# A change to a kernel

A Trainium2 kernel in raw Bass. Each change is traced through the code before it is run; then its result is given, and at the end why.

## The inputs

From the reference program:

~~~python
kernel_name = 'mk_decoder_postln_d1_seqx_r4_21fa3b'
~~~

The reference program's inputs, by name, type and shape:

~~~text
x: float32 [4, 512, 256]
ctx_1024: float32 [4, 1024, 256]
L0_attn_ln_gamma: float32 [256]
L0_attn_ln_beta: float32 [256]
L0_attn_q_gamma: float32 [64]
L0_attn_k_gamma: float32 [64]
L0_attn_w_q: float32 [256, 256]
L0_attn_w_k: float32 [256, 256]
L0_attn_w_v: float32 [256, 256]
L0_attn_w_o: float32 [256, 256]
L0_attn_b_o: float32 [256]
L0_xattn_cos: float32 [1024, 32]
L0_xattn_sin: float32 [1024, 32]
L0_xattn_ln_lat_g: float32 [256]
L0_xattn_ln_lat_b: float32 [256]
L0_xattn_ln_ctx_g: float32 [256]
L0_xattn_ln_ctx_b: float32 [256]
L0_xattn_Wq: float32 [256, 1024]
L0_xattn_Wkv: float32 [256, 2048]
L0_xattn_Wo: float32 [1024, 256]
L0_xattn_bo: float32 [256]
L0_ffn_g1: float32 [256]
L0_ffn_Wq: float32 [256, 256]
L0_ffn_Wdkv: float32 [256, 128]
L0_ffn_Wuk: float32 [128, 256]
L0_ffn_Wuv: float32 [128, 256]
L0_ffn_Wo: float32 [256, 256]
L0_ffn_g2: float32 [256]
L0_ffn_gate_w: float32 [256, 8]
L0_ffn_w1: float32 [8, 256, 512]
L0_ffn_w2: float32 [8, 512, 256]
~~~

## The kernel

This version passes the check below. Parts that the changes do not touch are left out, as marked.

~~~python
from contextlib import ExitStack
import numpy as np
import concourse.bass as bass
from concourse import mybir
ALU = mybir.AluOpType
ACT = mybir.ActivationFunctionType
AX = mybir.AxisListType
F32 = mybir.dt.float32
F32R = mybir.dt.float32r
I32 = mybir.dt.int32
BF16 = mybir.dt.bfloat16
P = 128
B, S, D = 4, 512, 256
KD = D // P
TB = S // P
NT = B * TB
UP = 32
RSQRT_MAGIC = 0x5F3759DF
def as32(ap):
    return ap.bitcast(F32)
class Chain:
    def __init__(self, eng, sem):
        self.eng, self.sem, self.n, self.base = eng, sem, 0, 0
    def start(self, base):
        self.n, self.base = 0, base
    def step(self, ins):
        self.n += 1
        ins.then_inc(self.sem, 1)
        self.eng.wait_ge(self.sem, UP + self.base + self.n)
# ... lines 30 to 33 left out
    for _ in range(steps):
# ... lines 35 to 47 left out
class Scope:
    def __init__(self, nc, ctx, tag, sems):
        self.nc, self.ctx, self.tag, self.sems = nc, ctx, tag, sems
    def sb(self, name, shape, dt=F32):
        return self.ctx.enter_context(self.nc.sbuf_tensor(f"{self.tag}_{name}", shape, dt))
    def ps(self, name, shape, dt=F32):
        return self.ctx.enter_context(self.nc.psum_tensor(f"{self.tag}_{name}", shape, dt))
    def sem(self, name):
        return self.sems.of[f"{self.tag}_{name}"]
    def dma_sem(self, name):
        return self.ctx.enter_context(self.nc.semaphore(f"{self.tag}_{name}"))
# ... lines 59 to 65 left out
        last = nc.vector.bn_stats(st[:, i, :], x)
    ch.step(last)
    nc.vector.memset(tmp[:, 0:1], 0.0)
    for i, _ in enumerate(tiles):
        last = nc.vector.bn_aggr(mv[:, i, :], st[:, i, :])
# ... lines 71 to 93 left out
AG = 2 * AH
SA_SEMS = ("split_done", "dve_steps", "xn_ready", "xs_ready", "tp_full", "tp_free_act", "tp_free_dve", "qkv_full",
           "qkv_free", "stacked", "s_full", "max_ready", "exp_ready", "norm_ready", "av_done", "o_free", "y_full",
           "y_added", "v_ready", "later_split", "w_high")
def self_attention(nc, sems, X, ident, later, ctx_dram, w_kv, w_q, x_dram, ln_g, ln_b, q_g, k_g, wqT, wkT, wvT, woT, b_o):
    with ExitStack() as ctx:
        sc = Scope(nc, ctx, "sa", sems)
        w_hi = sc.sb("w_hi", [P, KD, 3 * D], F32R)
        w_lo = sc.sb("w_lo", [P, KD, 3 * D], F32R)
        wo = sc.sb("wo", [P, KD, D])
        g_in = sc.sb("g_in", [P, KD])
# ... lines 105 to 109 left out
        rstd = sc.sb("rstd", [P, NT])
        tmp = sc.sb("tmp", [P, TB * AG])
        xn = sc.sb("xn", [P, TB, D])
        xT = sc.sb("xT", [P, KD, S])
# ... lines 114 to 127 left out
        w_st = prob[:, 0:3, :].rearrange("p a n -> p (a n)").rearrange("p (k n) -> p k n", k=KD)
# ... lines 129 to 135 left out
        loaded, x0_loaded, x_loaded, later_loaded = sc.dma_sem("loaded"), sc.dma_sem("x0_loaded"), sc.dma_sem("x_loaded"), sc.dma_sem("later_loaded")
        later_split = sc.sem("later_split")
        w_high, split_done = sc.sem("w_high"), sc.sem("split_done")
        dve_steps = sc.sem("dve_steps")
        xn_ready, xs_ready = sc.sem("xn_ready"), sc.sem("xs_ready")
        tp_full, tp_free_act, tp_free_dve = sc.sem("tp_full"), sc.sem("tp_free_act"), sc.sem("tp_free_dve")
# ... lines 142 to 145 left out
        y_full, y_added, v_ready = sc.sem("y_full"), sc.sem("y_added"), sc.sem("v_ready")
        N_ST = 3 * AH
        UN = AH * TB
# ... lines 149 to 153 left out
        first = Fills([f for u in sorted(next_fills) for f in next_fills[u]])
        steady = Fills([f for u in range(UN + 3) for f in turns.get(u, []) + next_fills.get(u, [])])
        final = Fills([f for u in range(UN + 3) for f in turns.get(u, [])])
# ... lines 157 to 159 left out
        START = (first, 0, 0, 0)
        block = ctx.enter_context(nc.Block())
        @block.sync
        def _(sp):
# ... lines 164 to 176 left out
            for n in range(3):
                if n > 0:
                    sp.wait_ge(later_split, UP + 2 * n)
                if n < KD:
                    for j in range(2):
                        rows = w_kv[n * P:(n + 1) * P, j * XH * XD:(j + 1) * XH * XD]
# ... lines 183 to 202 left out
        def _(pe):
            def fill(c, f):
# ... lines 205 to 231 left out
            def qkv(i, b):
# ... lines 233 to 235 left out
                for out, c0, n in ((p_qk, 0, 2 * D), (p_v, 2 * D, D)):
                    steps = [(x, w, k) for x, w in ((xh, w_hi), (xh, w_lo), (xl, w_hi)) for k in range(KD)]
# ... lines 238 to 512 left out
XH, XD = 16, 64
# ... lines 514 to 518 left out
XA_SEMS = ("dve_steps", "normed", "ln_normed", "xs_ready", "ls_ready", "bg_full", "bg_act", "rot_ready",
# ... lines 520 to 524 left out
        sc = Scope(nc, ctx, "xw", sems)
# ... lines 526 to 530 left out
def cross_attention(nc, sems, X, ident, weights, ctx_dram, cos, sin, lat_g, lat_b, ctx_g, ctx_b, w_o, b_o):
    with ExitStack() as ctx:
        sc = Scope(nc, ctx, "xa", sems)
        wq, wkv_hi, wkv_lo, cx = weights.wq, weights.wkv_hi, weights.wkv_lo, weights.cx
        wo = sc.sb("wo", [P, XP, D])
        g_in = sc.sb("g_in", [P, 2, KD])
# ... lines 537 to 540 left out
        ones = sc.sb("ones", [P, XD])
        NL = max(CT + TB, NT)
        st = sc.sb("st", [P, NL, 6])
        mv = sc.sb("mv", [P, NL, 2])
        rstd = sc.sb("rstd", [P, NL])
        tmp = sc.sb("tmp", [P, NL])
# ... lines 547 to 559 left out
        spread = sc.sb("spread", [P, 2 * S // P])
# ... lines 561 to 592 left out
        order = [(0, f) for f in FIRST] + [x for b in range(B) for u in range(NU) for x in fills_at(b, u)]
# ... lines 594 to 605 left out
        def slot(b, k):
# ... lines 607 to 663 left out
        def _(pe):
            pe.wait_ge(m["pool_steps"], UP + 1)
            def product(out, x, w, halves):
                steps = [(x[i], w[j], k) for i, j in halves for k in range(KD)]
# ... lines 668 to 709 left out
            def scores(b, u):
# ... lines 711 to 714 left out
                for j in range(2):
                    rows = slice(j * XD, (j + 1) * XD)
# ... lines 717 to 853 left out
        def _(dve):
# ... lines 855 to 908 left out
                nc.vector.tensor_tensor(cT_lo[:, :, :], cT[:, :, :], as32(cT_hi[:, :, :]), ALU.subtract).then_inc(m["xs_ready"], 1)
# ... lines 910 to 916 left out
                nc.vector.tensor_tensor(x, p_sum[:, :].rearrange("p (a d) -> p a d", d=D), x, ALU.add).then_inc(m["y_added"], 1)
# ... lines 918 to 926 left out
            def chunk(b, u):
# ... lines 928 to 933 left out
                if c >= 1:
                    if c == 1:
                        dve.wait_ge(m["sum_full"], UP + g - 1)
                        first = ex[:, (u - 1) % 4, :, :]
                    else:
                        dve.wait_ge(m["added"], UP + g * (PC - 1) + c - 1)
                        first = acc[:, p % 2, :, :]
# ... lines 941 to 996 left out
            ch.step(nc.vector.reciprocal(rcp[:, :], p_sum[:, :]))
            divide(b, k)
            for h in range(TB // 2):
                dve.wait_ge(m["y_full"], UP + 2 * b + h + 1)
                t = b * TB + 2 * h
                x = X[:, t:t + 2, :]
                nc.vector.tensor_tensor(x, p_s[:, h, :, 0:D], x, ALU.add).then_inc(m["y_added"], 1)
# ... lines 1004 to 1007 left out
LAT = 128
LP = LH // 2
LG = LH // 4
MASKED = -1e30
KEPT = TB * (TB + 1) // 2 * P
FIRST = [i * (i + 1) // 2 * P for i in range(TB)]
# ... lines 1014 to 1024 stand in the diff
        w_lo = sc.sb("w_lo", [P, KD, D + LAT], F32R)
        u_hi = sc.sb("u_hi", [P, 2 * D], F32R)
        u_lo = sc.sb("u_lo", [P, 2 * D], F32R)
        wo = sc.sb("wo", [P, KD, D])
        g_in = sc.sb("g_in", [P, KD])
        st = sc.sb("st", [P, NT, 6])
        mv = sc.sb("mv", [P, NT, 2])
        rstd = sc.sb("rstd", [P, NT])
        tmp = sc.sb("tmp", [P, NT])
        xn = sc.sb("xn", [P, TB, D])
        xT = sc.sb("xT", [P, KD, S])
        xh = sc.sb("xh", [P, KD, S], F32R)
        xl = sc.sb("xl", [P, KD, S], F32R)
        cT = xT[:, 0, :]
        ch_ = sc.sb("ch", [P, S], F32R)
# ... lines 1040 to 1042 left out
        v_next = xn
# ... lines 1044 to 1049 left out
        nmx = sc.sb("nmx", [P, LH, TB])
        rc = sc.sb("rc", [P, TB, 4])
        prob = sc.sb("prob", [P, NB_P, KEPT])
        pT0 = sc.sb("pT0", [P, 4, 3, S])
        w_st = flat(pT0[:, 0, :, :])[:, 0:KD * (D + LAT)].rearrange("p (k n) -> p k n", k=KD)
        u_st = pT0[:, 1, 0, :]
        pT = [big[:, 0:4 * 3 * S].rearrange("p (h t n) -> p h t n", h=4, t=3), pT0[:, :, :, :]]
# ... lines 1057 to 1062 stand in the diff
        p_s = sc.ps("p_s", [P, NB_S, S])
        p_o = sc.ps("p_o", [P, S])
        m = {n: sc.sem(n) for n in LA_SEMS} | {n: sc.dma_sem(n) for n in LA_DMA_SEMS}
        BANKS = [[(3, 0)], [(2, P), (0, 0)], [(1, 0)]]
        PROJ = [("C", 0), ("Q", 0), ("Q", 1)] + [("KV", i) for i in range(TB)]
        NPJ = len(PROJ)
# ... lines 1069 to 1077 left out
        BANK = {more: {f: i % NB_S for i, f in enumerate(USERS[more])} for more in (False, True)}
        BANK["first"] = {f: i % NB_S for i, f in enumerate(PROJ)}
        assert len(USERS[True]) % NB_S == 0
        turned_rows = [("T", kk) for kk in range(KD)]
        turned_stacks = [("ST", a) for a in range(2 * LP)]
        NORM_AT = {LAG + 9: 0, LAG + 13: 1}
        def fills(more):
            items = []
            for s in range(LH + LAG):
# ... lines 1087 to 1090 left out
                if s in NORM_AT:
                    items += [("N", NORM_AT[s])]
            items += (turned_stacks[0:LP] if more else []) + [("N", 2), ("N", 3)] + (turned_stacks[LP:] if more else [])
            return Fills(items + [("O", 0), ("O", 1)], ("N",))
        first, steady, final = Fills(turned_rows + turned_stacks), fills(True), fills(False)
        def counts(b, more):
            p = steady if more else final
            return p, first.count + b * steady.count, first.act[-1] + b * steady.act[-1], first.dve[-1] + b * steady.dve[-1]
        START = (first, 0, 0, 0)
# ... lines 1100 to 1104 left out
        def _(sp):
            sp.dma_start(w_st[:, :, 0:D], w_q.rearrange("(k p) n -> p k n", p=P)).then_inc(m["loaded"], 16)
            sp.dma_start(w_st[:, :, D:D + LAT], w_dkv.rearrange("(k p) n -> p k n", p=P)).then_inc(m["loaded"], 16)
            sp.dma_start(u_st[:, 0:D], w_uk).then_inc(m["loaded"], 16)
            sp.dma_start(u_st[:, D:2 * D], w_uv).then_inc(m["loaded"], 16)
            with nc.allow_non_contiguous_dma("small vector"):
                sp.dma_start(g_in[:, :], g_dram.rearrange("(k p) -> p k", p=P)).then_inc(m["loaded"], 16)
# ... lines 1112 to 1119 stand in the diff
            nc.gpsimd.memset(v[:, :, :, LD + 1:32], 0.0).then_inc(m["pool_steps"], 1)
            nc.gpsimd.memset(as32(qT[:, :, :]), 0.0).then_inc(m["pool_steps"], 1)
            nc.gpsimd.memset(mask_b[:, :], 0.0).then_inc(m["pool_steps"], 1)
            nc.gpsimd.memset(ident_b[:, :], 0.0).then_inc(m["pool_steps"], 1)
            pool.wait_ge(m["pool_steps"], UP + 5)
            nc.gpsimd.affine_select(out=mask_b[:, :], in_=mask_b[:, :], compare_op=ALU.is_ge, fill=MASKED, base=0,
                                    pattern=[[-1, P]], channel_multiplier=1).then_inc(m["pool_steps"], 1)
            nc.gpsimd.affine_select(out=ident_b[:, :], in_=ident_b[:, :], compare_op=ALU.not_equal, fill=1.0, base=0,
                                    pattern=[[-1, P]], channel_multiplier=1).then_inc(m["pool_steps"], 1)
        @block.tensor
        def _(pe):
            def fill(c, f):
                plan, _, act0, dve0 = c
                n = plan.no[f]
                pe.wait_ge(m["tp_free_act"], UP + act0 + plan.act[max(n - 1, 0)])
                pe.wait_ge(m["tp_free_dve"], UP + dve0 + plan.dve[max(n - 1, 0)])
                return p_tp[:, n % 2, :]
            def emptied(c, f):
                plan, _, act0, dve0 = c
                n = plan.no[f]
                pe.wait_ge(m["tp_free_act"], UP + act0 + plan.act[n + 1])
                pe.wait_ge(m["tp_free_dve"], UP + dve0 + plan.dve[n + 1])
            def turn_rows(c, f, b):
                if f[1] == 0:
                    pe.wait_ge(m["xn_ready"], UP + b + 1)
                bank = fill(c, f)
                for i in range(TB):
                    last = nc.tensor.transpose(bank[:, i * P:(i + 1) * P], xn[:, i, f[1] * P:(f[1] + 1) * P], ident[:, :])
                last.then_inc(m["tp_full"], 1)
            def turn_stack(c, f, b):
# ... lines 1150 to 1155 left out
                last.then_inc(m["tp_full"], 1)
            def project(f, b, bank):
                out = p_s[:, bank, :]
                steps = [(x, w, kk) for x, w in ((xh, w_hi), (xh, w_lo), (xl, w_hi)) for kk in range(KD)]
                if f[0] == "C":
                    pe.wait_ge(m["xs_ready"], UP + b + 1)
# ... lines 1162 to 1176 left out
            def turn_sums(c, g, b):
# ... lines 1178 to 1181 left out
                last.then_inc(m["tp_full"], 1)
            def turn_normed(c, k, b):
                emptied(c, ("N", LG - 1))
                bank = fill(c, ("O", k))
                rows = on[:, :, :, :, :].rearrange("p i g a d -> p i (g a d)")
# ... lines 1187 to 1189 left out
            def attention(b, more):
                c = counts(b, more)
                users = USERS[more]
                def take(f):
                    n = users.index(f)
                    if n >= NB_S:
                        before = users[n - NB_S]
# ... lines 1197 to 1285 left out
        def _(act):
# ... lines 1287 to 1297 left out
            def rows_out(c, b):
                plan, fills0, _, _ = c
                act.wait_ge(m["tp_full"], UP + fills0 + plan.no[("T", 0)] + 1)
                nc.scalar.activation(xT[:, 0, :], p_tp[:, 0, :], ACT.Identity, scale=g_in[:, 0:1]).then_inc(m["tp_free_act"], 1)
# ... lines 1302 to 1376 left out
        def _(dve):
# ... lines 1378 to 1384 left out
            def rows(b):
# ... lines 1386 to 1389 left out
            def rows_out(c):
                plan, fills0, _, _ = c
                dve.wait_ge(m["tp_full"], UP + fills0 + plan.no[("T", 1)] + 1)
                nc.vector.tensor_scalar(xT[:, 1, :], p_tp[:, 1, :], g_in[:, 1:2], None, ALU.mult).then_inc(m["tp_free_dve"], 1)
# ... lines 1394 to 1399 left out
                nc.vector.tensor_tensor(xl[:, :, :], xT[:, :, :], as32(xh[:, :, :]), ALU.subtract).then_inc(m["xs_ready"], 1)
# ... lines 1401 to 1426 left out
            def attention(b, more):
# ... lines 1428 to 1441 left out
                        nc.vector.tensor_copy(pT[h // 4 % 2][:, h % 4, n, c0:S], p_tp[:, plan.bank(("P", h, n)), c0:S]).then_inc(m["tp_free_dve"], 1)
# ... lines 1443 to 1452 left out
                                last = nc.vector.tensor_reduce(nmx[:, s, i:i + 1], p_s[:, BANK[more][("S", s, n)], c0:c0 + nk], AX.X, ALU.max,
                                                               negate=True)
# ... lines 1455 to 1479 left out
                dve.wait_ge(m["y_full"], UP + b + 1)
                dve.wait_ge(m["x2_stored"], 16)
                for i in range(TB):
                    x = flat(tile_of(X, b * TB + i))
                    last = nc.vector.tensor_tensor(x, p_s[:, i // 2, (i % 2) * D:(i % 2 + 1) * D], x, ALU.add)
                last.then_inc(m["y_added"], 1)
                dve.wait_ge(m["y_added"], UP + b + 1)
            ch.start(0)
            rms(0, TB)
            before = ch.n
            rows(0)
            dve.wait_ge(m["loaded"], W_LOADS)
            rows_out(START)
            split_rows(START)
            dve.wait_ge(m["w_high"], UP + 1)
            nc.vector.tensor_tensor(w_lo[:, :, :], w_st, as32(w_hi[:, :, :]), ALU.subtract).then_inc(m["w_split"], 1)
# ... lines 1496 to 1499 left out
            dve.wait_ge(m["pool_steps"], UP + 7)
            stack(0, slice(0, 2))
            for f in turned_stacks:
                stack_out(START, f)
            first_steps, loop_steps = ch.n, ch.n - before - start_extra + LG
            with dve.Fori(0, B - 1) as b:
                ch.start(first_steps + b * loop_steps)
                attention(b, True)
                assert ch.n == loop_steps, (ch.n, loop_steps)
            ch.start(first_steps + (B - 1) * loop_steps)
            attention(B - 1, False)
# ... lines 1511 to 1558 stand in the diff
            with nc.allow_non_contiguous_dma("small vectors"):
# ... lines 1560 to 1601 stand in the diff
            for nb in range(NB):
# ... lines 1603 to 1669 stand in the diff
            xs = [X[:, t, :] for t in range(NT)]
            row_stats(nc, ch, xs, st, mv, tmp)
# ... lines 1672 to 1690 stand in the diff
            for t in range(NT):
                last = nc.vector.max_index(ix[:, t, :], mx[:, t, :], lg[:, t, :])
# ... lines 1693 to 1754 stand in the diff
            last.then_inc(m["final"], 1)
def program(nc, x, w, out, until=9):
    with ExitStack() as ctx:
        X = ctx.enter_context(nc.sbuf_tensor("X", [P, NT, D], F32))
        ident = ctx.enter_context(nc.sbuf_tensor("ident", [P, P], F32))
        id_ready = ctx.enter_context(nc.semaphore("id_ready"))
        stored = ctx.enter_context(nc.semaphore("stored"))
        sems = Semaphores(nc, ctx, [f"{tag}_{n}" for tag, names in (("sa", SA_SEMS), ("xa", XA_SEMS), ("la", LA_SEMS), ("me", ME_SEMS))
                                    for n in names])
        with nc.Block() as block:
            @block.sync
            def _(sp):
                sems.raise_all(sp)
            @block.gpsimd
            def _(pool):
                nc.gpsimd.memset(ident[:, :], 0.0).then_inc(id_ready, 1)
                pool.wait_ge(id_ready, 1)
                nc.gpsimd.affine_select(out=ident[:, :], in_=ident[:, :], compare_op=ALU.not_equal, fill=1.0, base=0,
                                        pattern=[[-1, P]], channel_multiplier=1).then_inc(id_ready, 1)
        shared = ctx.enter_context(ExitStack())
        weights = CrossWeights(nc, shared, sems)
        self_attention(nc, sems, X, ident, weights, w["ctx_1024"], w["L0_xattn_Wkv"], w["L0_xattn_Wq"], x, w["L0_attn_ln_gamma"], w["L0_attn_ln_beta"], w["L0_attn_q_gamma"], w["L0_attn_k_gamma"],
                       w["L0_attn_w_q"], w["L0_attn_w_k"], w["L0_attn_w_v"], w["L0_attn_w_o"], w["L0_attn_b_o"])
        if until >= 2:
            cross_attention(nc, sems, X, ident, weights, w["ctx_1024"], w["L0_xattn_cos"], w["L0_xattn_sin"], w["L0_xattn_ln_lat_g"], w["L0_xattn_ln_lat_b"],
                            w["L0_xattn_ln_ctx_g"], w["L0_xattn_ln_ctx_b"], w["L0_xattn_Wo"],
                            w["L0_xattn_bo"])
# ... lines 1782 to 1791 stand in the diff
            def _(sp):
                sp.dma_start(out.rearrange("b (i p) d -> p (b i) d", p=P), X[:, 0:NT, :]).then_inc(stored, 16)
                sp.wait_ge(stored, 16)
_TRANSPOSED = ("L0_attn_w_q", "L0_attn_w_k", "L0_attn_w_v", "L0_attn_w_o")
def kernel(**inputs):
    import numpy as _np
# ... lines 1798 to 1802 left out
    for name, a in inputs.items():
        a = _np.asarray(a)
        a = _np.ascontiguousarray(a.T if name in _TRANSPOSED else a)
        arrays[f"in_{name}"] = a
        aps[name] = nc.dram_tensor(f"in_{name}", a.shape, _mybir.dt.from_np(a.dtype), kind="ExternalInput").ap()
    out = nc.dram_tensor("out_x", (B, S, D), _mybir.dt.float32, kind="ExternalOutput").ap()
# ... lines 1809 to 1811 left out
~~~

## The check

Each version is built for the chip and then run in the instruction-level simulator with its race detector on. The run must end, and the outputs must be finite and agree with the reference within bounds. A version can fail by a data race, a semaphore race, a deadlock, NaN or inf, wrong values, a read of memory that it has not written, or a refusal by the build. The simulator fills memory that was never written with NaN and refuses most reads of bytes that still belong to an earlier tile. The race detector takes semaphore waits and drains, with what follows from them, as order. Queue order serves between TensorE's matmuls and transposes, except in the row-tile case below; on another engine it does not order a compute instruction's write after an earlier compute instruction's read, whatever the distance. It also counts as data races, when nothing orders them, two engines on one PSUM bank and 32-partition quadrant, reads included; two matmuls from different row tiles of one tiling mode into one bank and quadrant; and two Pool instructions in which different Q7 cores both read or both write the same 16 partitions, the cores being counted from each operand's start partition. A wait on an engine's compute instruction covers its earlier compute instructions. Most reads of SBUF or PSUM bytes last written under another tensor's name are refused, padding included.

## Change 1, to the kernel above

~~~diff
--- before.py
+++ after.py
@@ -1014,11 +1014,11 @@
 NB_P = 4
 LAG = 2
 NB_S = 5
-LA_SEMS = ("w_high", "w_split", "u_split", "dve_steps", "pool_steps", "xn_ready", "xs_ready", "tp_full", "tp_free_act", "tp_free_dve",
+LA_SEMS = ("blank_ready", "w_high", "w_split", "u_split", "dve_steps", "pool_steps", "xn_ready", "xs_ready", "tp_full", "tp_free_act", "tp_free_dve",
            "cs_ready", "proj_full", "proj_out", "v_ready", "stacked", "s_full", "max_ready", "exp_ready",
            "av_done", "o_free", "y_full", "y_added")
-LA_DMA_SEMS = ("loaded", "x2_stored")
-def latent_attention(nc, sems, X, ident, x2_dram, g_dram, w_q, w_dkv, w_uk, w_uv, w_o):
+LA_DMA_SEMS = ("loaded", "x2_stored", "rows_blank")
+def latent_attention(nc, sems, X, ident, x2_dram, rows_dram, g_dram, w_q, w_dkv, w_uk, w_uv, w_o):
     with ExitStack() as ctx:
         sc = Scope(nc, ctx, "la", sems)
         w_hi = sc.sb("w_hi", [P, KD, D + LAT], F32R)
@@ -1057,6 +1057,7 @@
         oT = sc.sb("oT", [P, LG, S])
         on = sc.sb("on", [P, TB, LG, 4, LD])
         onT = sc.sb("onT", [P, KD, S])
+        blank = sc.sb("blank", [P, ROW])
         ident_b = sc.sb("ident_b", [P, P], BF16)
         mask_b = sc.sb("mask_b", [P, P], BF16)
         p_tp = sc.ps("p_tp", [P, 2, S])
@@ -1112,8 +1113,13 @@
             sp.dma_start(x2_dram, X[:, :, :]).then_inc(m["x2_stored"], 16)
             sp.wait_ge(m["loaded"], W_LOADS)
             sp.dma_start(wo[:, :, :], w_o.rearrange("(k p) n -> p k n", p=P)).then_inc(m["loaded"], 16)
+            sp.wait_ge(m["blank_ready"], UP + 1)
+            for i in range(SLOT_TILES):
+                sp.dma_start(rows_dram[i * P:(i + 1) * P, :], blank[:, :]).then_inc(m["rows_blank"], 16)
+            sp.wait_ge(m["rows_blank"], 16 * SLOT_TILES)
         @block.gpsimd
         def _(pool):
+            nc.gpsimd.memset(blank[:, :], 0.0).then_inc(m["blank_ready"], 1)
             pool.wait_ge(m["w_high"], UP + 1)
             nc.gpsimd.tensor_tensor(u_lo[:, :], u_st, as32(u_hi[:, :]), ALU.subtract).then_inc(m["u_split"], 1)
             nc.gpsimd.memset(v[:, :, :, LD:LD + 1], 1.0).then_inc(m["pool_steps"], 1)
@@ -1511,48 +1517,67 @@
 NE, EH = 8, 512
 EC = EH // P
 NB = NT // TB
-ME_SEMS = ("dve_steps", "iota_ready", "xn_ready", "tp_full", "tp_free", "ts_ready", "lg_full", "diff_ready",
-           "ediff_ready", "comb_ready", "x2_added", "combT_full", "combT_ready", "w_split", "h_full", "silu_ready", "h_ready",
-           "y_full", "y_added", "final")
-ME_DMA_SEMS = ("loaded", "comb_stored", "stored", "x2_loaded", "w_loaded")
-def experts(nc, sems, X, ident, x2_dram, g_dram, gate_w, w1, w2, comb_dram, out):
+SLOT_TILES = 2 * NT + NE - 1
+ROW = D + 2
+NX = 6
+ME_SEMS = ("dve_steps", "iota_ready", "masks_ready", "xn_ready", "tp_full", "tp_free", "lg_full", "diff_ready",
+           "ediff_ready", "scaled", "copied", "chosen", "ranked", "slots_ready", "tiles_ready", "x2_added", "x_turned", "t_ready", "h_full", "silu_ready",
+           "h_turned", "hT_ready", "y_full", "y_ready", "dest_ready", "final")
+ME_DMA_SEMS = ("loaded", "stored", "x2_loaded", "w_loaded", "scattered")
+def experts(nc, sems, X, ident, x2_dram, rows_dram, g_dram, gate_w, w1, w2, out):
     with ExitStack() as ctx:
         sc = Scope(nc, ctx, "me", sems)
-        T = NT * P
+        N = SLOT_TILES
         g_in = sc.sb("g_in", [P, KD])
         gate = sc.sb("gate", [P, KD, NE])
         st = sc.sb("st", [P, NT, 6])
         mv = sc.sb("mv", [P, NT, 2])
         rstd = sc.sb("rstd", [P, NT])
         tmp = sc.sb("tmp", [P, NT])
-        t_hi = sc.sb("t_hi", [P, KD, T], F32R)
-        t_lo = sc.sb("t_lo", [P, KD, T], F32R)
         lg = sc.sb("lg", [P, NT, NE])
         mx = sc.sb("mx", [P, NT, NE])
         ix = sc.sb("ix", [P, NT, NE], mybir.dt.uint32)
         top = sc.sb("top", [P, NT, 2])
         gt = sc.sb("gt", [P, 3, NT])
         num = sc.sb("num", [P, NE])
+        starts = sc.sb("starts", [P, N])
+        before = sc.sb("before", [P, P])
+        ones = sc.sb("ones", [P, P])
+        lower = sc.sb("lower", [P, NE, NE])
         oh = sc.sb("oh", [P, 2, NT, NE])
-        comb = sc.sb("comb", [P, NT, NE])
-        combT = sc.sb("combT", [P, P])
-        w_st = sc.sb("w_st", [P, 2, KD * EH])
-        w_hi = sc.sb("w_hi", [P, 2, 2, KD * EH], F32R)
-        w_lo = sc.sb("w_lo", [P, 2, 2, KD * EH], F32R)
-        cb = sc.sb("cb", [P, 2, T])
-        sg = sc.sb("sg", [P, 2, S])
-        h_hi = sc.sb("h_hi", [P, 2, EC, S], F32R)
-        h_lo = sc.sb("h_lo", [P, 2, EC, S], F32R)
-        xn = cb[:, :, :].rearrange("p a (t d) -> p (a t) d", d=D)
-        tT0 = sc.sb("tT0", [P, KD, S])
-        tT = [tT0, sg]
+        chosen = sc.sb("chosen", [P, NT, NE])
+        place = sc.sb("place", [P, NT, NE])
+        size = sc.sb("size", [P, NE])
+        size_i = sc.sb("size_i", [P, NE], I32)
+        first = sc.sb("first", [P, NE])
+        spread = sc.sb("spread", [P, NE, NE])
+        slot = sc.sb("slot", [P, 2, NT])
+        slot_i = sc.sb("slot_i", [P, 2, NT], I32)
+        reached = sc.sb("reached", [P, N, NE])
+        expert = sc.sb("expert", [P, N])
+        expert_i = sc.sb("expert_i", [P, N], I32)
+        xe = sc.sb("xe", [P, 2, NT, ROW])
+        tT = sc.sb("tT", [P, 2, KD, S])
+        w1s = sc.sb("w1s", [P, NE, KD, EH])
+        w2s = sc.sb("w2s", [P, NE, EC, D])
+        xt = sc.sb("xt", [P, NX, ROW])
+        dest = sc.sb("dest", [P, 4, 1], I32)
+        xT = sc.sb("xT", [P, 2, KD, P])
+        h = sc.sb("h", [P, 2, EH])
+        hT = sc.sb("hT", [P, 2, EH])
+        y = sc.sb("y", [P, 4, D])
         x2 = sc.sb("x2", [P, NT, D])
-        p_h = sc.ps("p_h", [P, 4, S])
-        p_y = sc.ps("p_y", [P, 2, 2, S])
+        y_in = [w1s[:, 0:4, :, :].rearrange("p e k n -> p (e k n)").rearrange("p (t d) -> p t d", d=D),
+                w1s[:, 4:8, :, :].rearrange("p e k n -> p (e k n)").rearrange("p (t d) -> p t d", d=D)]
+        y_dram = nc.dram_tensor("routed", [1 + 2 * NT * P, D], F32).ap()
+        p_t = sc.ps("p_t", [P, 2, S])
+        p_h = sc.ps("p_h", [P, 2, S])
+        p_ht = sc.ps("p_ht", [P, 2, S])
+        p_y = sc.ps("p_y", [P, 2, S])
         m = {n: sc.sem(n) for n in ME_SEMS} | {n: sc.dma_sem(n) for n in ME_DMA_SEMS}
-        w_loaded = m["w_loaded"]
-        cb_loaded = [sc.dma_sem(f"cb_loaded{i}") for i in range(2)]
-        NC = NB * EC
+        rows_loaded = [sc.dma_sem(f"rows_loaded{i}") for i in range(NX)]
+        y_scattered = [sc.dma_sem(f"y_scattered{i}") for i in range(4)]
+        y_loaded = [sc.dma_sem(f"y_loaded{i}") for i in range(2)]
         block = ctx.enter_context(nc.Block())
         @block.sync
         def _(sp):
@@ -1560,42 +1585,65 @@
                 sp.dma_start(g_in[:, :], g_dram.rearrange("(k p) -> p k", p=P)).then_inc(m["loaded"], 16)
                 sp.dma_start(gate[:, :, :], gate_w.rearrange("(k p) n -> p k n", p=P)).then_inc(m["loaded"], 16)
             sp.dma_start(x2[:, :, :], x2_dram).then_inc(m["x2_loaded"], 16)
-            sp.wait_ge(m["combT_ready"], UP + 1)
-            sp.dma_start(comb_dram.rearrange("e (t n) -> t e n", n=P), combT[:, :]).then_inc(m["comb_stored"], 16)
-            sp.wait_ge(m["comb_stored"], 16)
-            with sp.Fori(0, NE // 2) as ep:
-                for j in range(2):
-                    sp.wait_ge(m["h_ready"], UP + ep * 2 * NC - (1 - j) * NC)
-                    sp.dma_start(cb[:, j, :], comb_dram[bass.ds(2 * ep + j, 1), :].broadcast_to([P, T])).then_inc(cb_loaded[j], 16)
+            for e in range(NE):
+                sp.dma_start(w1s[:, e, :, :], w1[e].rearrange("(k p) n -> p k n", p=P)).then_inc(m["w_loaded"], 16)
+                sp.dma_start(w2s[:, e, :, :], w2[e].rearrange("(k p) n -> p k n", p=P)).then_inc(m["w_loaded"], 16)
+            sp.wait_ge(m["scattered"], 16 * 2 * NT)
+            for i in range(N):
+                if i >= NX:
+                    sp.wait_ge(m["x_turned"], UP + i - NX + 1)
+                    sp.wait_ge(m["dest_ready"], UP + i - NX + 1)
+                    sp.wait_ge(m["y_ready"], UP + i - NX + 1)
+                sp.dma_start(xt[:, i % NX, :], rows_dram[i * P:(i + 1) * P, :]).then_inc(rows_loaded[i % NX], 16)
+            sp.wait_ge(m["h_full"], UP + N)
+            for i in range(4):
+                sp.wait_ge(y_scattered[i], 16 * len(range(i, N, 4)))
+            for j in range(2):
+                sp.dma_start(y_in[j], y_dram[1 + j * NT * P:1 + (j + 1) * NT * P, :].rearrange("(t p) d -> p t d", p=P)).then_inc(y_loaded[j], 16)
             sp.wait_ge(m["final"], UP + 1)
             sp.dma_start(out.rearrange("b (i p) d -> p (b i) d", p=P), X[:, 0:NT, :]).then_inc(m["stored"], 16)
             sp.wait_ge(m["stored"], 16)
         @block.gpsimd
         def _(pool):
             nc.gpsimd.iota(num[:, :], [[1, NE]], base=0, channel_multiplier=0, allow_small_or_imprecise_dtypes=True).then_inc(m["iota_ready"], 1)
-            with pool.Fori(0, NE) as e:
-                pool.wait_ge(m["w_split"], UP + e)
-                pool.dma_start(w_st[:, 0, :].rearrange("p (k n) -> p k n", k=KD),
-                               w1[bass.ds(e, 1), :, :].rearrange("e (k p) n -> p (e k) n", p=P)).then_inc(w_loaded, 16)
-                pool.dma_start(w_st[:, 1, :].rearrange("p (k n) -> p k n", k=EC),
-                               w2[bass.ds(e, 1), :, :].rearrange("e (k p) n -> p (e k) n", p=P)).then_inc(w_loaded, 16)
+            nc.gpsimd.iota(starts[:, :], [[P, N]], base=0, channel_multiplier=0, allow_small_or_imprecise_dtypes=True).then_inc(m["iota_ready"], 1)
+            for j in range(2):
+                nc.gpsimd.iota(xe[:, j, :, D], [[P, NT]], base=1 + j * NT * P, channel_multiplier=1, allow_small_or_imprecise_dtypes=True)\
+                    .then_inc(m["iota_ready"], 1)
+            nc.gpsimd.memset(ones[:, :], 1.0).then_inc(m["masks_ready"], 1)
+            nc.gpsimd.memset(before[:, :], 1.0).then_inc(m["masks_ready"], 1)
+            pool.wait_ge(m["masks_ready"], UP + 2)
+            nc.gpsimd.affine_select(out=before[:, :], in_=before[:, :], compare_op=ALU.is_ge, fill=0.0, base=-1,
+                                    pattern=[[1, P]], channel_multiplier=-1).then_inc(m["masks_ready"], 1)
+            pool.wait_ge(m["iota_ready"], UP + 4)
+            pool.wait_ge(m["slots_ready"], UP + 1)
+            pool.wait_ge(m["copied"], UP + NT)
+            for t in range(NT):
+                for j in range(2):
+                    pool.indirect_dma_start(rows_dram[:, :], bass.IndirectOffsetOnAxis(ap=slot_i[:, j, t:t + 1], axis=0),
+                                            xe[:, j, t, :], None).then_inc(m["scattered"], 16)
+            for i in range(N):
+                pool.wait_ge(m["y_ready"], UP + i + 1)
+                pool.wait_ge(m["dest_ready"], UP + i + 1)
+                pool.indirect_dma_start(y_dram[:, :], bass.IndirectOffsetOnAxis(ap=dest[:, i % 4, :], axis=0),
+                                        y[:, i % 4, :], None).then_inc(y_scattered[i % 4], 16)
         @block.tensor
         def _(pe):
             pe.wait_ge(m["loaded"], 32)
             def turn(nb):
                 pe.wait_ge(m["xn_ready"], UP + nb + 1)
                 for k in range(KD):
-                    if nb > 1:
-                        pe.wait_ge(m["tp_free"], UP + KD * (nb - 2) + k + 1)
+                    if nb > 0:
+                        pe.wait_ge(m["tp_free"], UP + KD * (nb - 1) + k + 1)
                     for i in range(TB):
-                        last = nc.tensor.transpose(p_y[:, nb % 2, k, i * P:(i + 1) * P], xn[:, nb * TB + i, k * P:(k + 1) * P], ident[:, :])
+                        last = nc.tensor.transpose(p_t[:, k, i * P:(i + 1) * P], xe[:, 0, nb * TB + i, k * P:(k + 1) * P], ident[:, :])
                     last.then_inc(m["tp_full"], 1)
             def logits(nb):
                 pe.wait_ge(m["tp_free"], UP + KD * (nb + 1))
                 for i in range(TB):
                     t = nb * TB + i
                     for k in range(KD):
-                        last = nc.tensor.matmul(p_h[:, 2, t * NE:(t + 1) * NE], tT[nb % 2][:, k, i * P:(i + 1) * P], gate[:, k, :],
+                        last = nc.tensor.matmul(p_h[:, 0, t * NE:(t + 1) * NE], tT[:, nb % 2, k, i * P:(i + 1) * P], gate[:, k, :],
                                                 start=(k == 0), stop=(k == KD - 1))
                 last.then_inc(m["lg_full"], 1)
             turn(0)
@@ -1603,67 +1651,104 @@
                 if nb + 1 < NB:
                     turn(nb + 1)
                 logits(nb)
-            pe.wait_ge(m["comb_ready"], UP + 1)
-            nc.tensor.transpose(p_h[:, 3, 0:P], comb[:, :, :].rearrange("p t e -> p (t e)"), ident[:, :]).then_inc(m["combT_full"], 1)
-            pe.wait_ge(m["combT_ready"], UP + 1)
-            pe.wait_ge(m["ts_ready"], UP + NB)
-            def weights(j):
-                return [w[:, j, 0, :].rearrange("p (k n) -> p k n", k=KD) for w in (w_hi, w_lo)], \
-                       [w[:, j, 1, :].rearrange("p (k n) -> p k n", k=EC) for w in (w_hi, w_lo)]
-            def hidden(ep, j, nb, c):
-                (w1h, w1l), _ = weights(j)
-                r = nb * EC + c
-                pe.wait_ge(m["silu_ready"], UP + ep * 2 * NC + j * NC + r - 3)
-                steps = [(w, x, k) for w, x in ((w1h, t_hi), (w1l, t_hi), (w1h, t_lo)) for k in range(KD)]
-                for n, (w, x, k) in enumerate(steps):
-                    last = nc.tensor.matmul(p_h[:, r % 4, :], w[:, k, c * P:(c + 1) * P], x[:, k, nb * S:(nb + 1) * S],
-                                            start=(n == 0), stop=(n == len(steps) - 1))
+            pe.wait_ge(m["masks_ready"], UP + 3)
+            pe.wait_ge(m["chosen"], UP + 1)
+            rows = chosen[:, :, :].rearrange("p t e -> p (t e)")
+            nc.tensor.matmul(p_y[:, 0, 0:NT * NE], before[:, :], rows, start=True, stop=False)
+            for d in range(1, NT):
+                nc.tensor.matmul(p_y[:, 0, d * NE:NT * NE], ones[:, :], rows[:, 0:(NT - d) * NE], start=False, stop=(d == NT - 1))
+            for t in range(NT):
+                last = nc.tensor.matmul(p_y[:, 1, 0:NE], ones[:, :], rows[:, t * NE:(t + 1) * NE], start=(t == 0), stop=(t == NT - 1))
+            last.then_inc(m["ranked"], 1)
+            def turn_rows(i):
+                pe.wait_ge(rows_loaded[i % NX], 16 * (i // NX + 1))
+                if i >= 2:
+                    pe.wait_ge(m["t_ready"], UP + i - 1)
+                for k in range(KD):
+                    last = nc.tensor.transpose(p_t[:, i % 2, k * P:(k + 1) * P], xt[:, i % NX, k * P:(k + 1) * P], ident[:, :])
+                last.then_inc(m["x_turned"], 1)
+            def hidden(i):
+                e = pe.value_load(expert_i[0:1, i:i + 1], min_val=0, max_val=NE - 1)
+                pe.wait_ge(m["t_ready"], UP + i + 1)
+                if i >= 2:
+                    pe.wait_ge(m["silu_ready"], UP + i - 1)
+                for k in range(KD):
+                    last = nc.tensor.matmul(p_h[:, i % 2, :], xT[:, i % 2, k, :], w1s[:, bass.ds(e, 1), k, :].rearrange("p e n -> p (e n)"),
+                                            start=(k == 0), stop=(k == KD - 1))
                 last.then_inc(m["h_full"], 1)
-            def back(ep, j, nb):
-                _, (w2h, w2l) = weights(j)
-                blocks = ep * 2 * NB + j * NB + nb
-                pe.wait_ge(m["h_ready"], UP + blocks * EC + EC)
-                pe.wait_ge(m["y_added"], UP + blocks - 1)
-                for i in range(TB):
-                    steps = [(x, w, c) for c in range(EC) for x, w in ((h_hi, w2h), (h_hi, w2l), (h_lo, w2h))]
-                    for n, (x, w, c) in enumerate(steps):
-                        last = nc.tensor.matmul(p_y[:, nb % 2, i // 2, (i % 2) * D:(i % 2 + 1) * D], x[:, nb % 2, c, i * P:(i + 1) * P],
-                                                w[:, c, :], start=(n == 0), stop=(n == len(steps) - 1))
+                return e
+            def turn_hidden(i):
+                pe.wait_ge(m["silu_ready"], UP + i + 1)
+                if i >= 2:
+                    pe.wait_ge(m["hT_ready"], UP + i - 1)
+                for c in range(EC):
+                    last = nc.tensor.transpose(p_ht[:, i % 2, c * P:(c + 1) * P], h[:, i % 2, c * P:(c + 1) * P], ident[:, :])
+                last.then_inc(m["h_turned"], 1)
+            def back(i, e):
+                pe.wait_ge(m["hT_ready"], UP + i + 1)
+                if i >= 2:
+                    pe.wait_ge(m["y_ready"], UP + i - 1)
+                for c in range(EC):
+                    last = nc.tensor.matmul(p_y[:, i % 2, 0:D], hT[:, i % 2, c * P:(c + 1) * P], w2s[:, bass.ds(e, 1), c, :].rearrange("p e n -> p (e n)"),
+                                            start=(c == 0), stop=(c == EC - 1))
                 last.then_inc(m["y_full"], 1)
-            def pair(ep, first):
-                for n in range(2 * NB):
-                    j, nb = divmod(n, NB)
-                    if nb == 0:
-                        pe.wait_ge(m["w_split"], UP + 2 * ep + j + 1)
-                    for c in range(EC):
-                        hidden(ep, j, nb, c)
-                    if n > 0:
-                        back(ep, *divmod(n - 1, NB))
-                    elif not first:
-                        back(ep - 1, 1, NB - 1)
-            pair(0, True)
-            with pe.Fori(1, NE // 2) as ep:
-                pair(ep, False)
-            back(NE // 2 - 1, 1, NB - 1)
+            pe.wait_ge(m["tiles_ready"], UP + 1)
+            pe.wait_ge(m["w_loaded"], 16 * 2 * NE)
+            turn_rows(0)
+            e = [hidden(0)]
+            turn_rows(1)
+            for i in range(N):
+                if i + 1 < N:
+                    e.append(hidden(i + 1))
+                turn_hidden(i)
+                if i > 0:
+                    back(i - 1, e[i - 1])
+                if i + 2 < N:
+                    turn_rows(i + 2)
+            back(N - 1, e[N - 1])
         @block.scalar
         def _(act):
             act.wait_ge(m["loaded"], 32)
+            act.wait_ge(m["scaled"], UP + 1)
             for nb in range(NB):
                 if nb > 1:
                     act.wait_ge(m["lg_full"], UP + nb - 1)
-                    act.wait_ge(m["ts_ready"], UP + nb - 1)
                 for k in range(KD):
                     act.wait_ge(m["tp_full"], UP + KD * nb + k + 1)
-                    nc.scalar.activation(tT[nb % 2][:, k, :], p_y[:, nb % 2, k, :], ACT.Identity, scale=g_in[:, k:k + 1]).then_inc(m["tp_free"], 1)
+                    nc.scalar.activation(tT[:, nb % 2, k, :], p_t[:, k, :], ACT.Identity, scale=g_in[:, k:k + 1]).then_inc(m["tp_free"], 1)
+            for t in range(NT):
+                nc.scalar.activation(xe[:, 1, t, 0:D], X[:, t, :], ACT.Copy, scale=rstd[:, t:t + 1]).then_inc(m["copied"], 1)
             act.wait_ge(m["diff_ready"], UP + 1)
             nc.scalar.activation(gt[:, 2, :], gt[:, 1, :], ACT.Exp).then_inc(m["ediff_ready"], 1)
-            act.wait_ge(m["combT_full"], UP + 1)
-            nc.scalar.activation(combT[:, :], p_h[:, 3, 0:P], ACT.Copy).then_inc(m["combT_ready"], 1)
-            with act.Fori(0, NE // 2) as ep:
-                for r in range(2 * NC):
-                    act.wait_ge(m["h_full"], UP + ep * 2 * NC + r + 1)
-                    act.wait_ge(m["h_ready"], UP + ep * 2 * NC + r - 1)
-                    nc.scalar.activation(sg[:, r % 2, :], p_h[:, r % 4, :], ACT.Silu).then_inc(m["silu_ready"], 1)
+            def rows_out(i):
+                act.wait_ge(m["x_turned"], UP + i + 1)
+                if i >= 2:
+                    act.wait_ge(m["h_full"], UP + i - 1)
+                for k in range(KD):
+                    last = nc.scalar.activation(xT[:, i % 2, k, :], p_t[:, i % 2, k * P:(k + 1) * P], ACT.Identity, scale=g_in[:, k:k + 1])
+                last.then_inc(m["t_ready"], 1)
+            def hidden_out(i):
+                act.wait_ge(m["h_full"], UP + i + 1)
+                if i >= 2:
+                    act.wait_ge(m["h_turned"], UP + i - 1)
+                nc.scalar.activation(h[:, i % 2, :], p_h[:, i % 2, :], ACT.Silu).then_inc(m["silu_ready"], 1)
+            def back_out(i):
+                act.wait_ge(m["y_full"], UP + i + 1)
+                act.wait_ge(m["dest_ready"], UP + i + 1)
+                if i >= 4:
+                    act.wait_ge(y_scattered[i % 4], 16 * (i // 4))
+                nc.scalar.activation(y[:, i % 4, :], p_y[:, i % 2, 0:D], ACT.Copy, scale=xt[:, i % NX, D + 1:D + 2]).then_inc(m["y_ready"], 1)
+            rows_out(0)
+            hidden_out(0)
+            rows_out(1)
+            for i in range(N):
+                if i + 1 < N:
+                    hidden_out(i + 1)
+                if i > 0:
+                    back_out(i - 1)
+                if i + 2 < N:
+                    rows_out(i + 2)
+            back_out(N - 1)
         @block.vector
         def _(dve):
             ch = Chain(dve, m["dve_steps"])
@@ -1672,19 +1757,19 @@
             ch.step(nc.vector.tensor_tensor(tmp[:, :], mv[:, :, 0], mv[:, :, 0], ALU.mult))
             ch.step(nc.vector.scalar_tensor_tensor(mv[:, :, 1], mv[:, :, 1], 1e-6, tmp[:, :], ALU.add, ALU.add))
             newton_rsqrt(nc, ch, rstd[:, :], mv[:, :, 1], tmp[:, :], None)
+            nc.vector.memset(tmp[:, 0:1], 0.0).then_inc(m["scaled"], 1)
             for t in range(NT):
-                last = nc.vector.tensor_scalar(xn[:, t, :], xs[t], rstd[:, t:t + 1], None, ALU.mult)
+                last = nc.vector.tensor_scalar(xe[:, 0, t, 0:D], xs[t], rstd[:, t:t + 1], None, ALU.mult)
                 if t % TB == TB - 1:
                     last.then_inc(m["xn_ready"], 1)
-            for nb in range(NB):
-                dve.wait_ge(m["tp_free"], UP + KD * (nb + 1))
-                c = slice(nb * S, (nb + 1) * S)
-                ch.step(nc.vector.tensor_copy(t_hi[:, :, c], tT[nb % 2][:, :, :]))
-                nc.vector.tensor_tensor(t_lo[:, :, c], tT[nb % 2][:, :, :], as32(t_hi[:, :, c]), ALU.subtract).then_inc(m["ts_ready"], 1)
             dve.wait_ge(m["x2_loaded"], 16)
-            dve.wait_ge(m["iota_ready"], UP + 1)
+            dve.wait_ge(m["copied"], UP + NT)
+            nc.vector.tensor_tensor(X[:, :, :], X[:, :, :], x2[:, :, :], ALU.add).then_inc(m["x2_added"], 1)
+            dve.wait_ge(m["iota_ready"], UP + 4)
+            nc.vector.tensor_tensor(lower[:, :, :], num[:, :].unsqueeze(2).broadcast_to([P, NE, NE]),
+                                    num[:, :].unsqueeze(1).broadcast_to([P, NE, NE]), ALU.is_gt)
             dve.wait_ge(m["lg_full"], UP + NB)
-            ch.step(nc.vector.tensor_copy(lg[:, :, :], p_h[:, 2, 0:NT * NE].rearrange("p (t e) -> p t e", e=NE)))
+            ch.step(nc.vector.tensor_copy(lg[:, :, :], p_h[:, 0, 0:NT * NE].rearrange("p (t e) -> p t e", e=NE)))
             for t in range(NT):
                 last = nc.vector.max(mx[:, t, :], lg[:, t, :])
             ch.step(last)
@@ -1693,62 +1778,52 @@
             nc.vector.tensor_tensor(gt[:, 1, :], mx[:, :, 1], mx[:, :, 0], ALU.subtract).then_inc(m["diff_ready"], 1)
             ch.step(nc.vector.memset(tmp[:, :], 0.0))
             ch.step(nc.vector.tensor_copy(top[:, :, :], ix[:, :, 0:2]))
-            dve.wait_ge(m["ediff_ready"], UP + 1)
-            ch.step(nc.vector.tensor_scalar_add(tmp[:, :], gt[:, 2, :], 1.0))
-            ch.step(nc.vector.reciprocal(gt[:, 0, :], tmp[:, :]))
-            nc.vector.tensor_tensor(gt[:, 1, :], gt[:, 2, :], gt[:, 0, :], ALU.mult)
             for j in range(2):
                 last = nc.vector.tensor_tensor(oh[:, j, :, :], num[:, :].unsqueeze(1).broadcast_to([P, NT, NE]),
                                                top[:, :, j:j + 1].broadcast_to([P, NT, NE]), ALU.is_equal)
             ch.step(last)
+            nc.vector.tensor_tensor(chosen[:, :, :], oh[:, 0, :, :], oh[:, 1, :, :], ALU.add).then_inc(m["chosen"], 1)
+            dve.wait_ge(m["ediff_ready"], UP + 1)
+            ch.step(nc.vector.tensor_scalar_add(tmp[:, :], gt[:, 2, :], 1.0))
+            ch.step(nc.vector.reciprocal(gt[:, 0, :], tmp[:, :]))
+            nc.vector.tensor_copy(xe[:, 0, :, D + 1], gt[:, 0, :])
+            nc.vector.tensor_tensor(xe[:, 1, :, D + 1], gt[:, 2, :], gt[:, 0, :], ALU.mult)
+            dve.wait_ge(m["ranked"], UP + 1)
+            ch.step(nc.vector.tensor_scalar(size_i[:, :], p_y[:, 1, 0:NE], float(P - 1), None, ALU.add))
+            ch.step(nc.vector.tensor_scalar(size_i[:, :], size_i[:, :], P.bit_length() - 1, None, ALU.arith_shift_right))
+            ch.step(nc.vector.tensor_scalar(size[:, :], size_i[:, :], 1.0, float(P), ALU.max, ALU.mult))
+            ch.step(nc.vector.tensor_tensor(spread[:, :, :], lower[:, :, :], size[:, :].unsqueeze(1).broadcast_to([P, NE, NE]), ALU.mult))
+            ch.step(nc.vector.tensor_reduce(first[:, :], spread[:, :, :], AX.X, ALU.add))
+            ch.step(nc.vector.tensor_tensor(place[:, :, :], p_y[:, 0, 0:NT * NE].rearrange("p (t e) -> p t e", e=NE),
+                                            first[:, :].unsqueeze(1).broadcast_to([P, NT, NE]), ALU.add))
             for j in range(2):
-                last = nc.vector.tensor_tensor(oh[:, j, :, :], oh[:, j, :, :], gt[:, j, :].unsqueeze(2).broadcast_to([P, NT, NE]), ALU.mult)
+                last = nc.vector.tensor_tensor(oh[:, j, :, :], oh[:, j, :, :], place[:, :, :], ALU.mult)
             ch.step(last)
-            nc.vector.tensor_tensor(comb[:, :, :], oh[:, 0, :, :], oh[:, 1, :, :], ALU.add).then_inc(m["comb_ready"], 1)
-            def split_weights(e, ep, j):
-                dve.wait_ge(w_loaded, 32 * (e + 1))
-                dve.wait_ge(m["y_full"], UP + ep * 2 * NB - (1 - j) * NB)
-                ch.step(nc.vector.tensor_copy(w_hi[:, j, :, :], w_st[:, :, :]))
-                nc.vector.tensor_tensor(w_lo[:, j, :, :], w_st[:, :, :], as32(w_hi[:, j, :, :]), ALU.subtract).then_inc(m["w_split"], 1)
-            def add(ep, j, nb):
-                dve.wait_ge(m["y_full"], UP + ep * 2 * NB + j * NB + nb + 1)
-                xb = X[:, nb * TB:(nb + 1) * TB, :]
-                nc.vector.tensor_tensor(xb, p_y[:, nb % 2, :, :].rearrange("p a (c d) -> p (a c) d", d=D), xb, ALU.add).then_inc(m["y_added"], 1)
-            def pair(ep, first, more):
-                for j in range(2):
-                    dve.wait_ge(cb_loaded[j], 16 * ep + 16)
-                    for nb in range(NB):
-                        for c in range(EC):
-                            r = j * NC + nb * EC + c
-                            dve.wait_ge(m["silu_ready"], UP + ep * 2 * NC + r + 1)
-                            s = sg[:, r % 2, :]
-                            ch.step(nc.vector.tensor_tensor(s, s, cb[:, j, nb * S:(nb + 1) * S], ALU.mult))
-                            dve.wait_ge(m["y_full"], UP + ep * 2 * NB + j * NB + nb - 1)
-                            ch.step(nc.vector.tensor_copy(h_hi[:, nb % 2, c, :], s))
-                            nc.vector.tensor_tensor(h_lo[:, nb % 2, c, :], s, as32(h_hi[:, nb % 2, c, :]), ALU.subtract).then_inc(m["h_ready"], 1)
-                            dve.wait_ge(m["h_ready"], UP + ep * 2 * NC + r + 1)
-                        if nb > 0:
-                            add(ep, j, nb - 1)
-                        elif j > 0:
-                            add(ep, j - 1, NB - 1)
-                        elif not first:
-                            add(ep - 1, 1, NB - 1)
-                        if nb == 1 and (j == 0 or more):
-                            split_weights(2 * ep + j + 1, ep + j, 1 - j)
-            split_weights(0, 0, 0)
-            nc.vector.tensor_tensor(X[:, :, :], X[:, :, :], x2[:, :, :], ALU.add).then_inc(m["x2_added"], 1)
+            ch.step(nc.vector.tensor_reduce(slot[:, :, :], oh[:, :, :, :], AX.X, ALU.add))
+            nc.vector.tensor_copy(slot_i[:, :, :], slot[:, :, :]).then_inc(m["slots_ready"], 1)
+            ch.step(nc.vector.tensor_tensor(reached[:, :, :], starts[:, :].unsqueeze(2).broadcast_to([P, N, NE]),
+                                            first[:, :].unsqueeze(1).broadcast_to([P, N, NE]), ALU.is_ge))
+            ch.step(nc.vector.tensor_reduce(expert[:, :], reached[:, :, :], AX.X, ALU.add))
+            nc.vector.tensor_scalar(expert_i[:, :], expert[:, :], 1.0, None, ALU.subtract).then_inc(m["tiles_ready"], 1)
+            def routes(i):
+                dve.wait_ge(rows_loaded[i % NX], 16 * (i // NX + 1))
+                if i >= 4:
+                    dve.wait_ge(y_scattered[i % 4], 16 * (i // 4))
+                    dve.wait_ge(m["y_ready"], UP + i - 3)
+                nc.vector.tensor_copy(dest[:, i % 4, :], xt[:, i % NX, D:D + 1]).then_inc(m["dest_ready"], 1)
+            def hidden_turned(i):
+                dve.wait_ge(m["h_turned"], UP + i + 1)
+                if i >= 2:
+                    dve.wait_ge(m["y_full"], UP + i - 1)
+                nc.vector.tensor_copy(hT[:, i % 2, :], p_ht[:, i % 2, :]).then_inc(m["hT_ready"], 1)
+            for i in range(N):
+                routes(i)
+                hidden_turned(i)
+            dve.wait_ge(y_loaded[0], 16)
             dve.wait_ge(m["x2_added"], UP + 1)
-            START = ch.n
-            pair(0, True, True)
-            STEPS = ch.n - START
-            with dve.Fori(1, NE // 2 - 1) as ep:
-                ch.start(START + ep * STEPS)
-                pair(ep, False, True)
-                assert ch.n == STEPS, (ch.n, STEPS)
-            ch.start(START + (NE // 2 - 1) * STEPS)
-            pair(NE // 2 - 1, False, False)
-            add(NE // 2 - 1, 1, NB - 1)
-            dve.wait_ge(m["y_added"], UP + NE * NB)
+            ch.step(nc.vector.tensor_tensor(X[:, :, :], X[:, :, :], y_in[0], ALU.add))
+            dve.wait_ge(y_loaded[1], 16)
+            ch.step(nc.vector.tensor_tensor(X[:, :, :], X[:, :, :], y_in[1], ALU.add))
             layer_norm_stats(nc, ch, xs, st, mv, rstd, tmp, 1e-5)
             for t in range(NT):
                 last = nc.vector.tensor_scalar(xs[t], xs[t], mv[:, t, 0:1], rstd[:, t:t + 1], ALU.subtract, ALU.mult)
@@ -1782,10 +1857,10 @@
         shared.close()
         if until >= 3:
             x2_dram = nc.dram_tensor("x2", [P, NT, D], F32).ap()
-            latent_attention(nc, sems, X, ident, x2_dram, w["L0_ffn_g1"], w["L0_ffn_Wq"], w["L0_ffn_Wdkv"], w["L0_ffn_Wuk"], w["L0_ffn_Wuv"], w["L0_ffn_Wo"])
+            rows_dram = nc.dram_tensor("rows", [SLOT_TILES * P, ROW], F32).ap()
+            latent_attention(nc, sems, X, ident, x2_dram, rows_dram, w["L0_ffn_g1"], w["L0_ffn_Wq"], w["L0_ffn_Wdkv"], w["L0_ffn_Wuk"], w["L0_ffn_Wuv"], w["L0_ffn_Wo"])
         if until >= 4:
-            comb_dram = nc.dram_tensor("comb", [NE, NT * P], F32).ap()
-            experts(nc, sems, X, ident, x2_dram, w["L0_ffn_g2"], w["L0_ffn_gate_w"], w["L0_ffn_w1"], w["L0_ffn_w2"], comb_dram, out)
+            experts(nc, sems, X, ident, x2_dram, rows_dram, w["L0_ffn_g2"], w["L0_ffn_gate_w"], w["L0_ffn_w1"], w["L0_ffn_w2"], out)
             return
         with nc.Block() as block:
             @block.sync
~~~

### Trace

1. Hunks in order.
- Latent attention: adds `blank` [P, ROW], semaphores `blank_ready` and `rows_blank`, and 39 zero-filling DMAs into `rows_dram`.
- Expert constants, tensors and PSUM: dense expert buffers go. Rank and slot tensors, `xe`, whole `w1s`/`w2s`, rings `xt`, `dest`, `y`, and `y_dram` come in. PSUM becomes `p_t`, `p_h`, `p_ht`, `p_y`, two banks each.
- SP: weight loads, row loads, return loads. Pool: iotas, masks, two families of indirect scatters.
- PE: turning, logits, rank matmuls, 39 tile stages. ACT: copies and evacuations. DVE: routing arithmetic, `dest`, `hT`, final adds.
- Call sites: `rows_dram` replaces `comb_dram`.

2. Space. N = 2*16+8-1 = 39. Large tensors in bytes: X 16384, xe 33024, tT 8192, w1s 32768, w2s 32768, xt 6192, xT 2048, h 4096, hT 4096, y 4096, x2 16384. With about 9 KB of small ones and `ident`, the total is near 169 KB, far under the roughly 208 KiB usable. PSUM is 4*2 banks = 8, exactly all. `blank` adds 1032 bytes to a phase whose other sizes are partly left out, so no total can be formed there.

3. `rows_dram` before reading. Pool fills `blank`, SP waits `blank_ready` at UP+1, then issues 39 DMAs and waits 16*39. Only the full total is waited for, so in-flight sharing of the semaphore is harmless. All 39*128 rows are written before any scatter. `pool_steps` counts stay at 5 and 7, since the new memset uses its own semaphore.

4. Turning and logits. turn(1) waits `tp_free` UP+1 and UP+2, the ACT reads of banks 0 and 1 for nb=0. turn(3) waits UP+5 and UP+6. ACT at nb=2 waits `lg_full` UP+1, so tT slot 0 has been consumed by logits(0), which PE issues before turn(2). No cycle.

5. Could `X += x2` overwrite X while earlier reads of X are running? ACT reads are covered by `dve.wait_ge(m["copied"], UP + NT)`. DVE's own `tensor_scalar` reads need more than queue order. The copies follow ACT's waits on all `tp_full`, which follow PE's wait on `xn_ready` UP+4, incremented by the t=15 instruction. The chain is complete. `rstd` for the ACT copies is covered by `scaled`, raised by an instruction after the Newton steps.

6. Ranks. `before` keeps 1 where j-p-1 >= 0, so the first matmul counts p<j. Matmuls d=1..15 add whole preceding tiles into columns d*8 to 128, whose bits were set by the first start=True over all 128 columns. `p_y[:,1]` gets the sizes in a different bank. DVE reads both after `ranked`.

7. Sizes. (count+127)>>7, at least 1, times 128. The sum of tiles is at most floor((4096+8*127)/128)=39; an expert with zero rows contributes 1 and leaves at most 39 too. `first` uses `lower[a,b]=a>b`, an exclusive prefix. `reached` minus one gives 0..7, and trailing tiles give 7. All integers are exact in fp32. `oh` is rewritten after `chosen` reads it; chained waits on later DVE steps lie between.

8. Row ids. `xe[..., D]` is 1+j*2048+t*128+p, at most 4096; `y_dram` has 4097 rows. Padding rows carry id 0 and weight 0, giving Silu(0)=0 and y=0. `y_in` reads rows 1..4096, each written once. No NaN source appears. Scatter sources: iotas by `iota_ready` UP+4 (num, starts, two ids), weights and slot columns by `slots_ready`, second copies by `copied`.

9. Tile pipeline, i=0,1: waits with i>=2 are skipped, and first uses of `p_t`, `p_h`, `p_y` follow `tiles_ready`, after DVE's reads of logits and ranks. ACT's reads of `p_t` finished before logits(3).
Middle i=6: SP waits `x_turned`, `dest_ready`, `y_ready` all UP+1, so every reader of xt slot 0 is done. PE waits `rows_loaded[0]` 32, `t_ready` UP+5 (rows_out(4)), `silu_ready` UP+5, `hT_ready` UP+5. DVE waits `y_full` UP+5, and `y_scattered[2]` 16. ACT waits `h_full` UP+5 before xT slot 0 and `y_scattered[2]` 16 before y slot 2.
Last i=38: `rows_loaded[2]` 16*7=112, with seven loads 2,8,...,38. `y_scattered[2]` 16*9, then SP asks 16*10 = len(2,6,...,38)*16.

10. Deadlock? DVE routes(4) needs scatter 0, which needs `y_ready` UP+1: back_out(0), which needs back(0), which PE issues in trip 1 after turn_hidden(1), itself needing only silu 2. hidden_turned(0) precedes routes(4). ACT rows_out(i+2) needs turn_rows(i+2), at the end of PE trip i, preceded by back(i-1), whose need is `hT_ready` UP+i. Everything points backwards. Load 6 needs back_out(0), which does not need it.

11. Semaphore reuse. Scatter i+4 is issued only after ACT and DVE passed their waits for scatter i, and load i+6 only after PE turned and DVE read tile i. Each wait can be met only by its own increments.

12. `y_in` aliases `w1s` under its own name. SP waits `h_full` UP+39 and all four `y_scattered`, so the last reader of w1s has finished. x2 and y additions are ordered by `x2_added` and a chain step.

13. DRAM writes between scatters. The 32 scatters into `rows_dram` hit distinct rows. Those into `y_dram` share row 0 when two tiles hold padding: scatters 37 and 38 may both be pure padding, and nothing orders them, since the slots differ. Within one DMA the index 0 is also repeated. The Trainium skill's DMA page says repeated scatter indices land one writer's data, and DMAs on one queue are not ordered. All candidate values are zero and row 0 is never read, so values are safe. Whether the detector records data-dependent DRAM rows is not settled by the printed lines; this is the open hazard.

14. Operand legality. Matmuls are fp32 into one bank of 512 columns or fewer; Pool touches no PSUM; iotas write fp32 with the imprecise flag. `w1s[:, bass.ds(e, 1), k, :].rearrange("p e n -> p (e n)")` merges a size-one dynamic dimension, and 39 `value_load` calls take PE registers. No printed line limits either.

15. Weighing. Slots, banks, counts and values close. The riskiest new access is the scatter to row 0 of `y_dram`, harmless in value because padding rows are zero and `y_in` starts at row 1. Remaining doubt is a detector report on it or a builder refusal of the register use. A pass is the forecast.

Verdict before the run: it passes the check (chance of passing: 66 in 100).

### Result

The version failed with a data race.

~~~text
RaceCondition: Single-core race (core 0)
WRITE(routed) without proper synchronization with prior op WRITE(routed) that updates me_y_scattered0 to 32, but this WRITE only waited on me_y_scattered0 >= 16. Both are SDMA packets (numbered per (queue, engine) ring, over the whole run, in the order their producers registered them): prior is packets on SWDGE queue 0 (qPoolDynamic) engines 8,9,10,11,12,13,14,15 (#36 on engine 0); current is packets on SWDGE queue 0 (qPoolDynamic) engines 8,9,10,11,12,13,14,15 (#39 on engine 0): the two DMAs spray these bytes over their engines differently (or the simulator does not know which engine moves wh [cut]
Prior Instruction I-15308 :  PL DMACopy out=[dt.float32@routed_set:[[256, 4097], [1, 256]]] in=[dt.float32@me_y_set:[[1024, 128], [1, 256]], dt.int32@me_dest_set:[[4, 128], [1, 1]], R[Pool_last_index_15306]] queue=qPoolDynamic mode=Copy oob_is_err=True cce_op=AluOpType.bypass single_packet=False ant_dge_precooked=False  update:S[me_y_scattered0]+=16
Current Instruction I-15323 :  PL DMACopy out=[dt.float32@routed_set:[[256, 4097], [1, 256]]] in=[dt.float32@me_y_set+768:[[1024, 128], [1, 256]], dt.int32@me_dest_set+3:[[4, 128], [1, 1]], R[Pool_last_index_15321]] queue=qPoolDynamic mode=Copy oob_is_err=True cce_op=AluOpType.bypass single_packet=False ant_dge_precooked=False  update:S[me_y_scattered3]+=16
~~~

## Trying a fix

Step 13 found it: both writes to `routed` put padding on row 0. The prior raises `me_y_scattered0` to 32, so it is scatter 4; the current, at `me_y_set+768`, is by #36 and #39 scatter 7. Pool must wait out each scatter before the next.

~~~diff
--- before.py
+++ after.py
@@ -1626,4 +1626,6 @@
                 pool.wait_ge(m["y_ready"], UP + i + 1)
                 pool.wait_ge(m["dest_ready"], UP + i + 1)
+                if i > 0:
+                    pool.wait_ge(y_scattered[(i - 1) % 4], 16 * ((i - 1) // 4 + 1))
                 pool.indirect_dma_start(y_dram[:, :], bass.IndirectOffsetOnAxis(ap=dest[:, i % 4, :], axis=0),
                                         y[:, i % 4, :], None).then_inc(y_scattered[i % 4], 16)
~~~

Scatter 7 now follows a wait for scatter 6, whose issue followed scatter 5 and scatter 4, so every pair on row 0 is ordered. The last wait is `y_scattered[1]` at 160 before scatter 38, met by ten scatters. Each wait needs only an issued scatter, so no cycle arises, and no later increment can fill it. Repeated row 0 inside one DMA remains, harmless in value. A later hidden fault is the main doubt. Chance of passing: 86 in 100.

The patched version passed the check.

The run confirms that ordering every scatter after the one before closes the race; the patched version was not run on a chip. The patch adds more order than needed: it gives up all overlap between scatters into `y_dram`, those without padding included. Repeats of row 0 within one DMA stay, and no wait can separate them. Distinct ids for unused slots, with rows added to `y_dram` to hold them, should mend both.

## Why change 1 failed

The check counts two unordered DMA writes to the same bytes as a race whatever their values, and the Trainium skill's DMA page says that DMAs through one engine are not ordered; a wait on the earlier one's completion orders them. Before the change `experts` had no indirect scatter and no shared dump row. By the code only the checker objects: all writes to row 0 are zeros, and `y_in` starts at row 1.

The trace in hindsight. Step 13 found that scatters into `y_dram` share row 0 and that nothing orders them, then let "values are safe" weigh against a check that fails on a data race whatever the values. Zero data and an unread row answer the chip's question, not the detector's.

It also named scatters 37 and 38 as the example. Any expert whose count is not a multiple of 128 leaves padding in its last tile, so sharing can begin early. The wait arithmetic `16 * (i // 4)`, already behind the numbers of step 9, shows that only scatter i-4 of the same slot is awaited, so up to three earlier scatters can still be in flight.

Step 11 is true of semaphore values but says nothing about destinations. Step 15 called the hazard harmless in value, kept a detector report as a remaining doubt, and forecast a pass. The patched version changed nothing but the order of the scatters and passed, so that doubt was the deciding one.

To carry over. When padding rows of several indirect scatters in flight go to one dump row, treat it as a write-write data race even if the values are equal and the row is never read; check that destinations are distinct across every scatter left outstanding, or that a completion wait orders those that share one.
